# A change to a kernel

A Trainium2 kernel in raw Bass. Each change is traced through the code before it is run; then its result is given, and at the end why.

## The inputs

From the reference program:

~~~python
kernel_name = 'mk_prb_d2_jaxref_r4_139f95'
~~~

The reference program's inputs, by name, type and shape:

~~~text
L0_attn_x: float32 [4, 1024, 256]
L0_attn_W_qkv: float32 [256, 768]
L0_attn_b_qkv: float32 [768]
L0_attn_W_out: float32 [256, 256]
L0_attn_b_out: float32 [256]
L0_ffn_Wq: float32 [256, 256]
L0_ffn_routers: float32 [255, 256]
L0_ffn_leaf_keys: float32 [256, 256]
L0_ffn_leaf_values: float32 [256, 256]
L0_ffn_Wout_w: float32 [256, 256]
L0_ffn_Wout_b: float32 [256]
L1_attn_W_kqv: float32 [256, 768]
L1_attn_b_kqv: float32 [768]
L1_attn_W_o: float32 [256, 256]
L1_attn_b_o: float32 [256]
L1_ffn_router_w: float32 [256, 8]
L1_ffn_gate_w: float32 [8, 256, 256]
L1_ffn_up_w: float32 [8, 256, 256]
L1_ffn_down_w: float32 [8, 256, 256]
L1_ffn_shared_gate_w: float32 [256, 512]
L1_ffn_shared_up_w: float32 [256, 512]
L1_ffn_shared_down_w: float32 [512, 256]
~~~

## The kernel

This version passes the check below. Parts that the changes do not touch are left out, as marked.

~~~python
from contextlib import ExitStack
import concourse.bass as bass
from concourse import mybir
F32 = mybir.dt.float32
BF16 = mybir.dt.bfloat16
F32R = mybir.dt.float32r
ACT = mybir.ActivationFunctionType
ALU = mybir.AluOpType
AX = mybir.AxisListType
P = 128
B, T, D = 4, 1024, 256
N = B * T
NT = N // P
TB = T // P
KD = D // P
H, DK = 16, 16
NODE = 255
DEPTH = 8
E, ES = 8, 2
EA = E + ES
FF = 256
C = 512
NC_ = T // C
EPS = 1e-5
SCALE = 1.0 / DK ** 0.5
# ... lines 26 to 28 left out
G4 = 4
NG = H // G4
PAIRS = [(0, 0), (0, 1), (1, 0), (1, 1), (0, 2), (2, 0)]
ROWS = len(PAIRS) * DK
ROWS_M = ROWS + 3
class Steps:
# ... lines 35 to 40 left out
    def enter(self, i, per):
        self.outer.append((self.at, self.n))
        self.at, self.n = self.at + self.n + i * per, 0
    def leave(self, count, per):
        assert self.n == per, (self.n, per)
        self.at, self.n = self.outer.pop()
        self.n += count * per
def spread(main, other):
    merged, k = [], 0
    for i, item in enumerate(main):
        merged.append(item)
        upto = len(other) * (i + 1) // len(main)
        merged += other[k:upto]
        k = upto
    return merged
steps = [(qc, kt) for qc in range(NC_) for kt in range(4 * (qc + 1))]
units = [(hh, i, part) for hh in range(G4) for i in range(TB) for part in range(1 + (i >= 4))]
NS_, NU = len(steps), len(units)
AT = NU // 8
# ... lines 60 to 67 stand in the diff
        for t in range(NS_):
            found = []
            if g + 1 < NG:
                found = [("A", g + 1, u) for u in range(AT * t, min(NU, AT * t + AT))]
                if AT * t < NU <= AT * t + AT:
                    found.append(("N", g + 1, 0))
            more = t + 1 < NS_
            order += found[0:2] + [("S0", g, t + 1)] * more + found[2:3] + [("S1", g, t + 1)] * more
            order += found[3:4] + [("PV", g, t)] + found[4:]
# ... lines 77 to 88 stand in the diff
        back, more = j > 0, j + 1 < TB
        for e in ("K0", "H0", "K0L", "H1", "K1", "H2", "T0", "K1A", "H3", "T1", "H4", "H5", "T1L", "T2",
                  "H6", "H7", "T3", "H8", "H9", "H10"):
            if e[0] == "H":
                order.append((e, j))
            elif e[0] == "K" and back:
                order.append((e, j - 1))
            elif e[0] == "T" and more:
                order.append((e, j + 1))
    return order + [(e, TB - 1) for e in ("K0", "K0L", "K1", "K1A")]
def expert_order():
    order = []
    for q in range(NQ + 2):
        for e, lag in (("G", 0), ("X", 1), ("U", 0), ("D", 2), ("M", 0)):
            if 0 <= q - lag < NQ:
                order.append((e, q - lag))
    return order
ATTENTION, TILES, EXPERTS = attention_order(), tile_order(), expert_order()
BOTH = spread(EXPERTS, TILES)
USES = [e for e in TILES if e[0] in ("T1", "T2", "T3", "K0", "K1")]
TILE_USE = {e: n for n, e in enumerate(USES)}
# ... lines 110 to 115 stand in the diff
def build(nc, x, w_qkv, b_qkv, w_out, b_out0, wq, routersT, leafT, woutT, wout_b, w_kqv, b_kqv, b_kq, w_o,
          b_o, router_w, w_gate, w_up, w_down, out):
    ctx = ExitStack()
    with ctx:
        def sb(name, shape, dt=F32):
            return ctx.enter_context(nc.sbuf_tensor(name, shape, dt))
        xs = sb("xs", [P, NT, D])
        wqkv_r = sb("wqkv_r", [P, 2, KD, 3 * D], F32R)
        rq_r = sb("rq_r", [P, 2, KD, D], F32R)
        wout_r = sb("wout_r", [P, 2, KD, D], F32R)
        lw_r = sb("lw_r", [P, 2, KD, D], F32R)
        wkqv_r = sb("wkqv_r", [P, 2, KD, 3 * D], F32R)
        wo_r = sb("wo_r", [P, 2, KD, D], F32R)
        rw_r = sb("rw_r", [P, 2, KD, E], F32R)
        rw_s = sb("rw_s", [P, KD, E])
# ... lines 131 to 134 left out
        ident = sb("ident", [P, P])
# ... lines 136 to 146 left out
        xbT = sb("xbT", [P, 2, KD, T], F32R)
        nmp = sb("nmp", [P, G4, TB, 2])
        nm = sb("nm", [P, TB, G4])
        nmr = sb("nmr", [P, TB, G4])
        nmb = sb("nmb", [P, TB, G4], BF16)
        ns = sb("ns", [P, TB, 3, G4])
        rc = sb("rc", [P, G4, G4])
        LG = sb("LG", [P, TB, E])
        LP = sb("LP", [P, TB, E])
        CMB = sb("CMB", [P, TB, E])
# ... lines 157 to 164 left out
        free, pieces = [0], []
        def take(shape, dt=F32, rows=P):
            words = 1
            for n in shape:
                words *= n
            if dt == BF16:
                words //= 2
            pieces.append(nc.alloc_sbuf_tensor_at(f"piece{len(pieces)}", [rows, *shape], dt, offset=base + 4 * free[0]))
            free[0] += (words + 7) // 8 * 8
            assert free[0] <= AREA, free[0]
            return pieces[-1][(slice(None),) * (1 + len(shape))]
# ... lines 176 to 181 stand in the diff
        ctxN = take([TB, D])
        CA = take([C])
        NR = take([T], BF16, rows=3 * G4)
        cT8 = take([T], rows=E)
# ... lines 186 to 192 stand in the diff
        cb = [take([T]) for _ in range(2)]
        SG = [take([C]) for _ in range(2)]
        HS = [take([C]) for _ in range(2)]
        HF = [take([C]) for _ in range(2)]
        h_at = free[0]
        HR = [take([2, C], F32R) for _ in range(4)]
        tiles_at = free[0]
        free[0] = h_at
        YT = take([KD, NC_, C])
        free[0] = tiles_at
        prod = take([H, H, DK])
        qkv = [take([H, 3, DK]) for _ in range(2)]
        gates = [take([D]) for _ in range(2)]
        xn = [take([D]) for _ in range(2)]
        xnT = [take([2, KD, P], F32R) for _ in range(2)]
# ... lines 208 to 211 left out
        ctx0 = [take([H, DK]) for _ in range(2)]
        tree = [take([2 ** l]) for l in range(1, DEPTH)]
        leaf = [take([D // 2, 2]) for _ in range(2)]
        clT = [take([2, 4, P], F32R) for _ in range(2)]
        free[0] = 0
        wq_s, rT_s, lT_s, wwT_s = (take([KD, D]) for _ in range(4))
        wqkv_s, wkqv_s = (take([KD, 3 * D]) for _ in range(2))
        wout_s, wo_s = (take([KD, D]) for _ in range(2))
        eraw = [take([KD, 3 * FF]) for _ in range(2)]
        ehl = [take([2, KD, 3 * FF], F32R) for _ in range(2)]
        assert free[0] <= tiles_at
        free[0] = tiles_at
# ... lines 224 to 226 left out
        PS = ctx.enter_context(nc.psum_tensor("PS", [P, 8, C], F32))
        ACC, TILE = 3, 7
        scr_parts = nc.dram_tensor("scr_parts", (4, P, 3, T), BF16).ap()
        scr_ones = nc.dram_tensor("scr_ones", (3 * G4, T), BF16).ap()
        scr_cmb = nc.dram_tensor("scr_cmb", (EA, T), F32).ap()
        scr_w = nc.dram_tensor("scr_w", (EA, P, 2, KD, 3 * FF), F32).ap()
        s = {name: ctx.enter_context(nc.semaphore(name)) for name in (
            "folds_loaded x_loaded others_loaded w_loaded const_done fold_done high_done low_done brow_loaded "
            "bsum_ready blow_ready bias_ready ones_stored consts_ready eraw0 eraw1 ehigh_done elow_done e_stored0 e_stored1 "
            "d_step p_step "
            "var_ready rstd_ready xn_ready xT_done xhigh_ready xlow_ready half_ready proj1_done "
            "proj2_done qkv_ready tanh_done gate_ready mulp_done part_reduced shifted probs_ready "
# ... lines 239 to 250 stand in the diff
        def W(eng, name, b, per, c):
            if c > 0:
                eng.wait_ge(s[name] if isinstance(name, str) else name, b * per + c)
        block = ctx.enter_context(nc.Block())
        @block.sync
        def _(sp):
            xv = x.rearrange("(n p) d -> p n d", p=P)
            wv = lambda w: w.rearrange("(k p) n -> p k n", p=P)
            row = lambda a: a.rearrange("(o n) -> o n", o=1)
            sp.dma_start(xs[:, 0:TB, :], xv[:, 0:TB, :]).then_inc(s["x_loaded"], 16)
            for dst, src in ((wq_s, wq), (rT_s, routersT), (lT_s, leafT), (wwT_s, woutT)):
                sp.dma_start(dst, wv(src)).then_inc(s["folds_loaded"], 16)
            for o, src in ((0, b_qkv), (3 * D, b_out0), (6 * D, wout_b), (5 * D, b_o)):
                sp.dma_start(braw[:, o:o + src.shape[0]], row(src)).then_inc(s["brow_loaded"], 16)
            sp.dma_start(braw[:, 4 * D:5 * D], row(b_kqv)[:, 2 * D:3 * D]).then_inc(s["brow_loaded"], 16)
            for dst, src in ((wqkv_s, w_qkv), (wout_s, w_out), (wkqv_s, w_kqv), (wo_s, w_o), (rw_s[:, :, :], router_w)):
                sp.dma_start(dst, wv(src)).then_inc(s["w_loaded"], 16)
            sp.dma_start(bkq[:, :], b_kq).then_inc(s["w_loaded"], 16)
            sp.wait_ge(s["consts_ready"], 1)
            sp.dma_start(scr_ones, NR).then_inc(s["ones_stored"], 16)
            for c in range(NC_):
                sp.dma_start(scr_cmb[E:EA, c * C:(c + 1) * C], plain_ones).then_inc(s["ones_stored"], 16)
            for e in range(EA + 1):
                if e < EA:
                    if e >= 2:
                        sp.wait_ge(s["elow_done"], e - 1)
                    for o, w in enumerate((w_gate, w_up, w_down)):
                        sp.dma_start(eraw[e % 2][:, :, o * FF:(o + 1) * FF], wv(w[e])).then_inc(eraw_loaded[e % 2], 16)
                if e == 1:
                    for i in range(1, B):
                        sp.dma_start(xs[:, i * TB:(i + 1) * TB, :], xv[:, i * TB:(i + 1) * TB, :]).then_inc(s["others_loaded"], 16)
                if e >= 1:
                    sp.wait_ge(s["elow_done"], e)
                    sp.dma_start(scr_w[e - 1], ehl[(e - 1) % 2].bitcast(F32)).then_inc(e_stored[(e - 1) % 2], 16)
            def attention(b):
                def store_parts(n):
                    W(sp, "parts_ready", b, 8, 4 * n + 4)
                    for blk in KQ_ORDER[2 * n:2 * n + 2]:
                        sp.dma_start(scr_parts[blk], parts[:, blk, :, :]).then_inc(s["parts_stored"], 16)
# ... lines 290 to 308 stand in the diff
                store_parts(1)
# ... lines 310 to 319 stand in the diff
                sp.dma_start(cb[slot], src).then_inc(ec[slot], 16)
            def experts(b):
                W(sp, "pv_done", b, NG * NS_, NG * NS_)
                W(sp, "cmb_stored", b, 16, 16)
                for e in range(2):
                    load_cb(e, e)
                for e in range(2, EA):
                    W(sp, "hf_ready", b, NQ, 4 * (e - 1))
                    load_cb(e, e % 2)
                W(sp, "y_added", b, TB, TB)
                ov = out.rearrange("(b n p) d -> b p n d", p=P, b=B)
                sp.dma_start(ov[bass.ds(b, 1), :, :, :].rearrange("o p n d -> p (o n) d"),
                             xs[:, bass.ds(b * TB, TB), :]).then_inc(s["stored"], 16)
            for slot in range(2):
                sp.wait_ge(e_stored[slot], 16 * (EA // 2))
            with sp.Fori(0, B - 1) as b:
# ... lines 336 to 339 left out
            sp.wait_ge(s["stored"], B * 16)
        @block.gpsimd
        def _(pool):
            G = nc.gpsimd
            step = Steps(pool, s["p_step"])
            step.did(G.memset(ident[:, :], 0.0))
            step.did(G.affine_select(out=ident[:, :], in_=ident[:, :], compare_op=ALU.not_equal, fill=1.0,
                                     base=0, pattern=[[-1, P]], channel_multiplier=1))
            G.memset(NR, 1.0)
# ... lines 349 to 358 left out
            G.tensor_scalar(identb[:, :], ident[:, :], 1.0, None, ALU.mult).then_inc(s["const_done"], 1)
# ... lines 360 to 363 left out
            def tile(kind, j, bt):
# ... lines 365 to 368 left out
                if h < len(SHARE):
# ... lines 370 to 373 left out
                    i = G.tensor_tensor(prod[:, a:z, :, :], q[:, a:z, :].unsqueeze(2).to_broadcast([P, z - a, H, DK]),
                                        k.unsqueeze(1).to_broadcast([P, z - a, H, DK]), ALU.mult)
# ... lines 376 to 378 left out
                for l in levels:
# ... lines 380 to 387 left out
                    to = leaf[sl] if l == DEPTH - 1 else tree[l].rearrange("p (n c) -> p n c", c=2)
                    step.did(G.tensor_tensor(to[:, :, 1], tree[l - 1], g[:, m - 1:2 * m - 1], ALU.mult))
                    i = G.tensor_tensor(to[:, :, 0], tree[l - 1], to[:, :, 1], ALU.subtract)
# ... lines 391 to 394 left out
                if 6 <= h < 6 + len(SHARE):
# ... lines 396 to 399 left out
                    i = G.tensor_tensor(prod[:, a:z, :, :], prob[:, a:z, :].unsqueeze(2).to_broadcast([P, z - a, DK, H]),
                                        v.rearrange("p g d -> p d g").unsqueeze(1).to_broadcast([P, z - a, DK, H]), ALU.mult)
                    if h - 6 == len(SHARE) - 1:
                        i.then_inc(s["mulp_done"], 1)
            def expert(kind, q, b):
                if kind != "M":
# ... lines 406 to 421 left out
            def both(b, events):
                for kind, n in events:
                    if kind[0] in "THK":
                        tile(kind, n, b + 1)
                    else:
                        expert(kind, n, b)
            def start(b):
# ... lines 429 to 435 stand in the diff
            pool.wait_ge(s["blow_ready"], 1)
            G.dma_start(bias_r[1:2, :], blow.bitcast(F32)).then_inc(s["bias_ready"], 16)
            power(1, 0)
            for kind, j in TILES:
                tile(kind, j, 0)
            per = TB * (1 + 2 * (DEPTH - 2) + 1)
            for slot in range(2):
# ... lines 443 to 454 left out
        def _(dve):
            V = nc.vector
            step = Steps(dve, s["d_step"])
            def low(to, whole, high):
                return V.tensor_tensor(to, whole, high.bitcast(F32), ALU.subtract)
            def norm_stats(tile0, sl, first=0):
                lo = sl * TB
                V.memset(pause[:, :], 0.0)
                for j in range(first, TB):
                    i = V.bn_stats(st[:, lo + j, :], xs[:, tile0 + j, :])
# ... lines 465 to 469 left out
                V.tensor_scalar(var[:, lo:lo + TB], mv[:, lo:lo + TB, 1], EPS, None, ALU.add).then_inc(s["var_ready"], 1)
# ... lines 471 to 475 left out
            V.tensor_tensor(braw[:, 3 * D:4 * D], braw[:, 3 * D:4 * D], braw[:, 6 * D:7 * D], ALU.add).then_inc(s["bsum_ready"], 1)
            dve.wait_ge(s["high_done"], 1)
            low(blow, braw[:, 0:6 * D], bias_r[0:1, :]).then_inc(s["blow_ready"], 1)
            for n, (r, w) in enumerate(((wqkv_r, wqkv_s), (wout_r, wout_s), (wkqv_r, wkqv_s), (wo_r, wo_s), (rw_r, rw_s[:, :, :]))):
                dve.wait_ge(s["high_done"], n + 2)
                low(r[:, 1, :, :], w, r[:, 0, :, :])
            dve.wait_ge(s["high_done"], 7)
            low(rq_r[:, 1, :, :], PS[:, 0:2, 0:D], rq_r[:, 0, :, :])
            low(lw_r[:, 1, :, :], PS[:, 2:4, 0:D], lw_r[:, 0, :, :]).then_inc(s["low_done"], 1)
            def tile(kind, j, bt):
                sl = j % 2
                q, k, v = (qkv[sl][:, :, i, :] for i in range(3))
                def scores(a, z):
                    return V.tensor_tensor(prod[:, a:z, :, :], q[:, a:z, :].unsqueeze(2).to_broadcast([P, z - a, H, DK]),
                                           k.unsqueeze(1).to_broadcast([P, z - a, H, DK]), ALU.mult)
                def values(a, z):
                    return V.tensor_tensor(prod[:, a:z, :, :], prob[:, a:z, :].unsqueeze(2).to_broadcast([P, z - a, DK, H]),
                                           v.rearrange("p g d -> p d g").unsqueeze(1).to_broadcast([P, z - a, DK, H]), ALU.mult)
                def summed(a, z):
                    return V.tensor_reduce(att[:, a:z, :], prod[:, a:z, :, :], AX.X, ALU.add)
                if kind == "T0":
                    W(dve, "xT_done", bt, TB, j - 1)
                    V.tensor_scalar(xn[sl], xs[:, bt * TB + j, :], mv[:, j, 0:1], rstd[:, j:j + 1],
                                    ALU.subtract, ALU.mult).then_inc(s["xn_ready"], 1)
                elif kind == "T1L":
                    W(dve, "xhigh_ready", bt, TB, j + 1)
                    i = low(xnT[sl][:, 1, :, :], PS[:, TILE, 0:D].rearrange("p (k t) -> p k t", k=KD), xnT[sl][:, 0, :, :])
                    i.then_inc(s["xlow_ready"], 1)
                elif kind == "H0":
                    W(dve, "qkv_ready", bt, TB, j + 1)
                    step.did(scores(*OWN[0]))
                elif kind == "H1":
                    step.did(scores(*OWN[1]))
                elif kind == "H2":
                    summed(*OWN[0])
                elif kind == "H3":
                    summed(*OWN[1])
                elif kind in ("H4", "H10"):
# ... lines 514 to 517 left out
                    if kind == "H10":
                        W(dve, "backT_done", bt, TB, j - 1)
                        V.tensor_tensor(ctx0[sl], att, mx.unsqueeze(2).to_broadcast([P, H, DK]), ALU.mult).then_inc(s["ctx_ready"], 1)
                elif kind == "H5":
                    step.did(V.tensor_reduce(mx, att, AX.X, ALU.max))
                    V.tensor_tensor(att, att, mx.unsqueeze(2).to_broadcast([P, H, H]), ALU.subtract).then_inc(s["shifted"], 1)
                elif kind == "H6":
                    W(dve, "probs_ready", bt, TB, j + 1)
                    step.did(V.tensor_reduce(sums, prob, AX.X, ALU.add))
                    V.reciprocal(mx, sums)
                    if j > 0:
                        V.bn_stats(st[:, TB + j - 1, :], xs[:, bt * TB + (j - 1), :])
                    step.did(values(*OWN[0]))
                elif kind == "H7":
                    step.did(values(*OWN[1]))
                elif kind == "H8":
                    summed(*OWN[0])
                elif kind == "H9":
                    summed(*OWN[1])
                elif kind == "K0L":
                    W(dve, "chigh_ready", bt, TB, j + 1)
                    i = low(clT[sl][:, 1, :, :], PS[:, TILE, :].rearrange("p (k t) -> p k t", k=4), clT[sl][:, 0, :, :])
                    i.then_inc(s["clow_ready"], 1)
                elif kind == "K1A":
                    W(dve, "out_done", bt, TB, j + 1)
                    V.tensor_tensor(xs[:, bt * TB + j, :], PS[:, TILE, 0:D], xs[:, bt * TB + j, :], ALU.add).then_inc(s["x2_done"], 1)
            def expert(kind, q, b):
                if kind == "M":
# ... lines 546 to 549 left out
                elif kind == "X":
                    W(dve, "hhigh_ready", b, NQ, q + 1)
                    low(HR[q % 4][:, 1, :], HF[q % 2], HR[q % 4][:, 0, :]).then_inc(s["hlow_ready"], 1)
            def both(b, events):
# ... lines 554 to 558 left out
                for j in range(TB):
                    W(dve, "yT_done", b, TB, j + 1)
                    V.tensor_tensor(xs[:, b * TB + j, :], PS[:, j % 2, 0:D], xs[:, b * TB + j, :], ALU.add).then_inc(s["y_added"], 1)
            def attention(b, more):
# ... lines 563 to 565 left out
                for j in range(TB):
                    W(dve, "lnT_done", b, TB, j - 1)
                    V.tensor_scalar(xn2[j % 2][:, :], xs[:, b * TB + j, :], mv[:, TB + j, 0:1], rstd[:, TB + j:TB + j + 1],
# ... lines 569 to 572 left out
                for u in range(8):
                    blk, c = KQ_ORDER[u // 2], u % 2
                    to = [parts[:, blk, p, c * C:(c + 1) * C] for p in range(3)]
                    W(dve, "kq_evac", b, 8, u + 1)
                    step.did(V.tensor_copy(to[0], XF[u % 2]))
                    step.did(V.tensor_tensor(RR, XF[u % 2], to[0], ALU.subtract))
                    step.did(V.tensor_copy(to[1], RR))
                    V.tensor_tensor(to[2], RR, to[1], ALU.subtract).then_inc(s["parts_ready"], 1)
                    if u < 7:
                        W(dve, "parts_ready", b, 8, u + 1)
                for kind, g, u in ATTENTION:
                    if kind == "A":
                        hh, i, part = units[u]
                        w = min(C, (i + 1) * P - part * C)
                        W(dve, "a_scored", b, NG * NU, g * NU + u + 1)
                        V.tensor_reduce(nmp[:, hh, i, part:part + 1], PS[:, u % 2, 0:w], AX.X, ALU.max).then_inc(s["a_maxed"], 1)
                    elif kind == "N":
                        W(dve, "a_maxed", b, NG * NU, (g + 1) * NU)
                        W(dve, "nsT_done", b, 2 * NG, 2 * g)
# ... lines 592 to 598 left out
                        V.tensor_tensor(ns[:, :, 2, :], nmr[:, :, :], nmb[:, :, :], ALU.subtract).then_inc(s["ns_ready"], 1)
                    elif kind == "STATS":
                        if more:
                            norm_stats((b + 1) * TB, 0)
                    elif kind == "R":
# ... lines 604 to 608 left out
                        step.did(V.tensor_reduce(lsum[:, :], LP[:, :, :], AX.X, ALU.add))
# ... lines 610 to 618 left out
                            i = V.match_replace(out=CMB[:, j, :], in_to_replace=rep8[:, j, :], in_values=LP[:, j, :], imm_value=0.0)
                        step.did(i)
                        V.tensor_tensor(CMB[:, :, :], LP[:, :, :], CMB[:, :, :], ALU.subtract).then_inc(s["cmb_ready"], 1)
                    elif kind == "CT":
                        k = 2 * g + u
                        W(dve, "ctxT_done", b, 2 * NG, k + 1)
                        got = PS[:, 2, :].rearrange("p (q h e) -> p q h e", q=4, h=G4)
                        step.did(V.reciprocal(rc[:, :, :], got[:, :, :, DK]))
# ... lines 627 to 646 stand in the diff
                tile(kind, j, 0)
                if i in marks:
                    e = marks.index(i)
                    dve.wait_ge(s["ehigh_done"], e + 1)
                    low(ehl[e % 2][:, 1, :, :], eraw[e % 2], ehl[e % 2][:, 0, :, :]).then_inc(s["elow_done"], 1)
            dve.wait_ge(s["others_loaded"], 16 * (B - 1))
            for slot in range(2):
                dve.wait_ge(e_stored[slot], 16 * (EA // 2))
            per = 4 + 8 * 3 + NG * 5 + 7 + 2 * NG + 6 * TB
# ... lines 656 to 664 left out
        def _(act):
            A = nc.scalar
            def tile(kind, j, bt):
                sl = j % 2
                if kind == "T1":
                    W(act, "xT_done", bt, TB, j + 1)
                    W(act, "proj2_done", bt, TB, j - 1)
                    A.copy(xnT[sl][:, 0, :, :], PS[:, TILE, 0:D].rearrange("p (k t) -> p k t", k=KD)).then_inc(s["xhigh_ready"], 1)
                elif kind == "T2":
# ... lines 674 to 677 left out
                    A.copy(t[:, 0:C], PS[:, TILE, :]).then_inc(s["half_ready"], 1)
                elif kind == "T3":
                    W(act, "proj2_done", bt, TB, j + 1)
                    t = qkv[sl].rearrange("p h c d -> p (h c d)")
                    A.copy(t[:, C:3 * D], PS[:, TILE, 0:3 * D - C]).then_inc(s["qkv_ready"], 1)
                    W(act, "leaf_ready", bt, TB, j - 1)
                    A.activation(gates[sl][:, 0:NODE], PS[:, TILE, D:D + NODE], ACT.Tanh, scale=0.5).then_inc(s["tanh_done"], 1)
                    W(act, "tanh_done", bt, TB, j + 1)
                    A.activation(gates[sl][:, 0:NODE], gates[sl][:, 0:NODE], ACT.Copy, scale=0.5, bias=0.5).then_inc(s["gate_ready"], 1)
                elif kind == "H5":
                    W(act, "shifted", bt, TB, j + 1)
                    W(act, "ctx_ready", bt, TB, j)
                    A.activation(prob, att, ACT.Exp, scale=SCALE).then_inc(s["probs_ready"], 1)
                elif kind == "K0":
                    W(act, "backT_done", bt, TB, j + 1)
                    W(act, "out_done", bt, TB, j - 1)
                    A.copy(clT[sl][:, 0, :, :], PS[:, TILE, :].rearrange("p (k t) -> p k t", k=4)).then_inc(s["chigh_ready"], 1)
            def expert(kind, q, b):
                if kind == "G":
                    W(act, "gu_done", b, 2 * NQ, 2 * q + 1)
                    W(act, "hs_ready", b, NQ, q - 1)
                    A.activation(SG[q % 2], PS[:, (2 * q) % 3, :], ACT.Silu).then_inc(s["silu_done"], 1)
                elif kind == "X":
                    W(act, "hf_ready", b, NQ, q + 1)
                    W(act, "y_done", b, NQ, q - 3)
                    A.copy(HR[q % 4][:, 0, :], HF[q % 2]).then_inc(s["hhigh_ready"], 1)
            def both(b, events):
# ... lines 705 to 710 left out
                A.copy(YT[:, 0, :, :], PS[:, ACC:ACC + 2, :])
                A.copy(YT[:, 1, :, :], PS[:, ACC + 2:ACC + 4, :]).then_inc(s["y_evac"], 1)
            def attention(b):
                for j in range(TB):
                    W(act, "lnT_done", b, TB, j + 1)
                    A.copy(xbT[:, 0, :, j * P:(j + 1) * P], PS[:, 4 + j % 2, 0:D].rearrange("p (k t) -> p k t", k=KD)).then_inc(s["bhigh_ready"], 1)
                for u in range(8):
                    W(act, "kq_done", b, 8, u + 1)
                    W(act, "parts_ready", b, 8, u - 1)
                    blk = KQ_ORDER[u // 2]
                    A.activation(XF[u % 2], PS[:, u % 4, :], ACT.Identity, bias=bkq[:, blk:blk + 1]).then_inc(s["kq_evac"], 1)
                for j in range(TB):
                    W(act, "v_done", b, TB, j + 1)
                    if j == 0:
                        W(act, "aug_ready", b, 1, 1)
# ... lines 726 to 740 stand in the diff
                    elif kind in ("S0", "S1"):
                        w, p = q_span(*steps[u])[1], int(kind[1])
                        if p == 0:
                            W(act, "pv_done", b, NG * NS_, g * NS_ + u - 1)
                        W(act, "s_scored", b, 2 * NG * NS_, 2 * (g * NS_ + u) + p + 1)
                        A.activation(PT[u % 2][:, 2 * p:2 * p + 2, 0:w], PS[:, 3 + 2 * p:5 + 2 * p, 0:w], ACT.Exp,
                                     scale=SCALE).then_inc(s["p_ready"], 1)
                    elif kind == "CE":
                        k = 2 * g + u
# ... lines 750 to 759 stand in the diff
            for r, w in ((wqkv_r, wqkv_s), (wout_r, wout_s), (wkqv_r, wkqv_s), (wo_r, wo_s), (rw_r, rw_s[:, :, :])):
                A.copy(r[:, 0, :, :], w).then_inc(s["high_done"], 1)
            act.wait_ge(s["fold_done"], 1)
            A.copy(rq_r[:, 0, :, :], PS[:, 0:2, 0:D])
            A.copy(lw_r[:, 0, :, :], PS[:, 2:4, 0:D]).then_inc(s["high_done"], 1)
            marks = [i for i, e in enumerate(TILES) if e[0] in ("H0", "H7")][:EA]
            for i, (kind, j) in enumerate(TILES):
                tile(kind, j, 0)
                if i in marks:
# ... lines 769 to 772 left out
                    A.copy(ehl[e % 2][:, 0, :, :], eraw[e % 2]).then_inc(s["ehigh_done"], 1)
# ... lines 774 to 781 left out
        def _(pe):
            M = nc.tensor
            def three(to, left, right, start, stop=True, blocks=range(KD)):
                passes = [(k, a, z) for k in blocks for a, z in ((0, 0), (0, 1), (1, 0))]
                for n, (k, a, z) in enumerate(passes):
                    last = M.matmul(to, left(a, k), right(z, k), start=start and n == 0, stop=stop and n + 1 == len(passes))
                return last
            def bias(to, at, n):
                M.matmul(to, ones_r[:, :], bias_r[:, at:at + n], start=True, stop=False)
            pe.wait_ge(s["folds_loaded"], 64)
            for bank, left, right in ((0, wq_s, rT_s), (2, lT_s, wwT_s)):
                for m in range(KD):
                    for k in range(KD):
                        last = M.matmul(PS[:, bank + m, 0:D], left[:, k, m * P:(m + 1) * P], right[:, k, :], start=k == 0, stop=k == KD - 1)
            last.then_inc(s["fold_done"], 1)
# ... lines 797 to 801 left out
            def tile(kind, j, bt):
# ... lines 803 to 808 left out
                if kind == "T1":
                    W(pe, "xn_ready", bt, TB, j + 1)
                    for k in range(KD):
                        last = M.transpose(PS[:, TILE, k * P:(k + 1) * P], xn[sl][:, k * P:(k + 1) * P], ident[:, :])
                    last.then_inc(s["xT_done"], 1)
                elif kind in ("T2", "T3"):
                    left = lambda a, k: xnT[sl][:, a, k, :]
                    if kind == "T2":
                        W(pe, "xlow_ready", bt, TB, j + 1)
                        bias(PS[:, TILE, :], BQKV, C)
                        three(PS[:, TILE, :], left, lambda z, k: wqkv_r[:, z, k, 0:C], False).then_inc(s["proj1_done"], 1)
                    else:
                        bias(PS[:, TILE, 0:D], BQKV + C, D)
                        three(PS[:, TILE, 0:D], left, lambda z, k: wqkv_r[:, z, k, C:3 * D], False)
                        three(PS[:, TILE, D:2 * D], left, lambda z, k: rq_r[:, z, k, :], True).then_inc(s["proj2_done"], 1)
                elif kind == "K0":
# ... lines 825 to 827 left out
                    for k in range(4):
                        a = (c, lf)[k // 2]
                        last = M.transpose(PS[:, TILE, k * P:(k + 1) * P], a[:, k % 2 * P:(k % 2 + 1) * P], ident[:, :])
                    last.then_inc(s["backT_done"], 1)
                elif kind == "K1":
                    W(pe, "clow_ready", bt, TB, j + 1)
                    to = PS[:, TILE, 0:D]
                    bias(to, BOUT, D)
                    three(to, lambda a, k: clT[sl][:, a, k, :], lambda z, k: wout_r[:, z, k, :], False, stop=False)
                    three(to, lambda a, k: clT[sl][:, a, 2 + k, :], lambda z, k: lw_r[:, z, k, :], False).then_inc(s["out_done"], 1)
            def expert(kind, q, b):
                v, f = divmod(q, 2)
                e, c = divmod(v, 2)
                if kind in ("G", "U"):
# ... lines 842 to 847 left out
                    three(PS[:, n % 3, :], lambda a, k: ww[e % 2][:, a, k, o:o + P], lambda z, k: xbT[:, z, k, c * C:(c + 1) * C],
                          True).then_inc(s["gu_done"], 1)
                elif kind == "D":
                    W(pe, "hlow_ready", b, NQ, q + 1)
                    for m in range(KD):
                        last = three(PS[:, ACC + 2 * m + c, :], lambda a, k: ww[e % 2][:, a, k, 2 * FF + m * P:2 * FF + (m + 1) * P],
                                     lambda z, k: HR[q % 4][:, z, :], e == 0 and f == 0, stop=e == EA - 1 and f == 1, blocks=[f])
                    last.then_inc(s["y_done"], 1)
            def both(b, events):
# ... lines 857 to 862 left out
                for j in range(TB):
                    W(pe, "y_added", b, TB, j - 1)
                    for m in range(KD):
                        last = M.transpose(PS[:, j % 2, m * P:(m + 1) * P], YT[:, m, j // 4, (j % 4) * P:(j % 4 + 1) * P], ident[:, :])
                    last.then_inc(s["yT_done"], 1)
            def attention(b):
                for j in range(TB):
                    W(pe, "ln_ready", b, TB, j + 1)
                    W(pe, "blow2_ready", b, TB, j - 1)
                    for k in range(KD):
                        last = M.transpose(PS[:, 4 + j % 2, k * P:(k + 1) * P], xn2[j % 2][:, k * P:(k + 1) * P], ident[:, :])
                    last.then_inc(s["lnT_done"], 1)
                for u in range(8):
# ... lines 876 to 879 left out
                    three(PS[:, u % 4, :], lambda a, k: wkqv_r[:, a, k, m * P:(m + 1) * P], lambda z, k: xbT[:, z, k, c * C:(c + 1) * C],
                          True).then_inc(s["kq_done"], 1)
                for j in range(TB):
                    W(pe, "v_evac", b, TB, j - 1)
                    left = lambda a, k: xbT[:, a, k, j * P:(j + 1) * P]
                    to = PS[:, 4 + j % 2, 0:D]
                    bias(to, BV, D)
                    three(to, left, lambda z, k: wkqv_r[:, z, k, 2 * D:3 * D], False)
# ... lines 888 to 900 stand in the diff
                                        start=True, stop=not diag)
# ... lines 902 to 908 stand in the diff
                            if c == 1:
                                W(pe, "nr_ready", b, 2 * NG, 2 * g + 1)
# ... lines 911 to 917 stand in the diff
                            W(pe, "cmbT_ready", b, 2, c)
                            for j in range(4):
                                last = M.transpose(PS[0:E, 2, j * P:(j + 1) * P], CMB[:, 4 * c + j, :], ident[:, :])
                            last.then_inc(s["cmbT_done"], 1)
                    elif kind in ("S0", "S1"):
                        qc, kt = steps[u]
# ... lines 924 to 930 stand in the diff
                            last = M.matmul(PS[:, 3 + hh, 0:w], K[0:ROWS_M, hh, kt * P:(kt + 1) * P], Q[0:ROWS_M, hh, q0:q0 + w],
                                            start=True, stop=not diag)
                            if diag:
                                last = M.matmul(PS[:, 3 + hh, 0:P], identb[:, :], mask_t[:, :], start=False, stop=True)
                        last.then_inc(s["s_scored"], 1)
                    elif kind == "PV":
                        qc, kt = steps[u]
                        q0, w = q_span(qc, kt)
                        W(pe, "p_ready", b, 2 * NG * NS_, 2 * (g * NS_ + u) + 2)
                        if kt == 0:
                            W(pe, "c_evac", b, 2 * NG, 2 * g + qc)
                            if g == 0:
                                W(pe, "v_evac", b, TB, TB)
                        for hh in range(G4):
                            last = M.matmul(PS[32 * hh:32 * hh + 32, 7, q0 - qc * C:q0 - qc * C + w], vaug[:, kt, g * G4 + hh, :],
                                            PT[u % 2][:, hh, 0:w], start=kt == 0, stop=kt == 4 * qc + 3)
                        last.then_inc(s["pv_done"], 1)
                    elif kind == "CT":
                        k = 2 * g + u
                        W(pe, "c_evac", b, 2 * NG, k + 1)
                        W(pe, "cn_done", b, 2 * NG, k)
                        W(pe, "nr_ready", b, 2 * NG, 2 * min(NG, g + 1 + u))
                        W(pe, "cmbT_ready", b, 2, 2)
# ... lines 954 to 973 stand in the diff
            with pe.Fori(0, B - 1) as b:
                attention(b)
                both(b, BOTH)
            attention(B - 1)
            both(B - 1, EXPERTS)
def kernel(**inputs):
    import numpy as np
# ... lines 981 to 983 left out
    blocks = lambda w: np.stack([w[:, i * FF:(i + 1) * FF] for i in range(ES)])
    laid = {
        "x": a["L0_attn_x"].reshape(N, D),
        "w_qkv": a["L0_attn_W_qkv"], "b_qkv": a["L0_attn_b_qkv"],
        "w_out": a["L0_attn_W_out"], "b_out0": a["L0_attn_b_out"],
        "wq": a["L0_ffn_Wq"], "routersT": np.pad(a["L0_ffn_routers"].T, ((0, 0), (0, 1))), "leafT": a["L0_ffn_leaf_values"].T,
        "woutT": a["L0_ffn_Wout_w"].T, "wout_b": a["L0_ffn_Wout_b"],
        "w_kqv": a["L1_attn_W_kqv"], "b_kqv": a["L1_attn_b_kqv"],
        "b_kq": a["L1_attn_b_kqv"][:2 * D].reshape(4, P).T,
# ... lines 993 to 1000 left out
    out = nc.dram_tensor("out_0", (N, D), F32, kind="ExternalOutput").ap()
    build(nc, *aps, out)
    r = run_bass_kernel_spmd(nc, [{f"in_{k}": v for k, v in laid.items()}], core_ids=[0])
    return r.results[0]["out_0"].reshape(B, T, D)
~~~

## The check

Each version is built for the chip and then run in the instruction-level simulator with its race detector on. The run must end, and the outputs must be finite and agree with the reference within bounds. A version can fail by a data race, a semaphore race, a deadlock, NaN or inf, wrong values, a read of memory that it has not written, or a refusal by the build. The simulator fills memory that was never written with NaN and refuses most reads of bytes that still belong to an earlier tile.

## Change 1, to the kernel above

~~~diff
--- before.py
+++ after.py
@@ -60,8 +60,12 @@
 KQ_ORDER = [0, 2, 1, 3]
 NV = NC_ * EA
 NQ = 2 * NV
+def outputs(first, end):
+    return [(e, 0, j - lag) for j in range(first, end + 1) for e, lag in (("O1", 0), ("O3", 1), ("O2", 0), ("O4", 1))
+            if first <= j - lag < end]
 def attention_order():
-    order = [("A", 0, u) for u in range(NU)] + [("N", 0, 0), ("R", 0, 0)]
+    order = [("A", 0, u) for u in range(NU)] + [("N", 0, 0), ("NT", 0, 0), ("R", 0, 0)]
+    early = outputs(0, TB // 2)
     pending = None
     for g in range(NG):
         order += [("S0", g, 0), ("S1", g, 0)]
@@ -77,12 +81,19 @@
             if pending:
                 order.append(pending)
                 pending = None
+            if AT * (t - 1) < NU <= AT * t and g + 1 < NG:
+                order.append(("NT", g + 1, 0))
+            if g + 1 == NG and t >= 5:
+                order += early[:3]
+                del early[:3]
             if t + 1 == NS_ or steps[t + 1][0] != steps[t][0]:
                 order.append(("CE", g, steps[t][0]))
                 pending = ("CT", g, steps[t][0])
             if g == 0 and t == 0:
                 order.append(("STATS", 0, 0))
-    return order + [pending]
+            if g == 0 and t == 2:
+                order.append(("RT", 0, 0))
+    return order + early + [pending] + outputs(TB // 2, TB)
 def tile_order():
     order = [(e, 0) for e in ("T0", "T1", "T1L", "T2", "T3")]
     for j in range(TB):
@@ -110,6 +121,8 @@
 LAST_READ = {"T1": "xlow_ready", "T2": "half_ready", "T3": "tanh_done", "K0": "clow_ready", "K1": "x2_done"}
 OWN = [(HP, HP + (H - HP + 1) // 2), (HP + (H - HP + 1) // 2, H)]
 SHARE = [(h, min(HP, h + 2)) for h in range(0, HP, 2)]
+def half_bank(u):
+    return slice(u % 2 * D, u % 2 * D + D)
 def q_span(qc, kt):
     first = max(qc * C, kt * P)
     return first, (qc + 1) * C - first
@@ -176,6 +189,13 @@
         parts = take([4, 3, T], BF16)
         QS = [take([G4, T], BF16) for _ in range(2)]
         KS = [take([G4, T], BF16) for _ in range(2)]
+        rest_at, free[0] = free[0], 0
+        QS.append(take([G4, T], BF16))
+        KS.append(take([G4, T], BF16))
+        assert free[0] <= 4 * 3 * T // 2
+        free[0] = 4 * 3 * T // 2 + G4 * T // 2
+        cT = [take([2, KD, P], F32R) for _ in range(2)]
+        free[0] = rest_at
         pt_at = free[0]
         PT = [take([G4, C]) for _ in range(2)]
         vaug = take([TB, H, 32])
@@ -186,7 +206,6 @@
         free[0] = pt_at
         XF = [take([C]) for _ in range(2)]
         RR = take([C])
-        cT = [take([2, KD, P], F32R) for _ in range(2)]
         free[0] = 0
         ww = [take([2, KD, 3 * FF], F32R) for _ in range(2)]
         assert free[0] <= 3 * 4 * T // 2
@@ -239,12 +258,12 @@
             "leaf_ready ctx_ready backT_done chigh_ready clow_ready out_done x2_done "
             "aug_ready ln_ready lnT_done bhigh_ready blow2_ready kq_done kq_evac parts_ready "
             "parts_stored v_done v_evac lshifted lprobs_ready cmb_ready cmbT_done cmbT_ready "
-            "cmb_stored stack0 stack1 neg0 neg1 a_scored a_maxed ns_ready nsT_done nr_ready "
+            "cmb_stored stack0 stack1 stack2 neg0 neg1 neg2 a_scored a_maxed ns_ready nsT_done nr_ready "
             "s_scored p_ready pv_done c_evac ctxT_done cn_done woT_done wohigh_ready wolow_ready "
             "wo_done wo_added "
             "ew0 ew1 ec0 ec1 gu_done silu_done hs_ready hf_ready hhigh_ready hlow_ready y_done "
             "y_evac yT_done y_added stored").split()}
-        stack, neg = [s["stack0"], s["stack1"]], [s["neg0"], s["neg1"]]
+        stack, neg = [s["stack0"], s["stack1"], s["stack2"]], [s["neg0"], s["neg1"], s["neg2"]]
         eraw_loaded = [s["eraw0"], s["eraw1"]]
         e_stored = [s["e_stored0"], s["e_stored1"]]
         ew, ec = [s["ew0"], s["ew1"]], [s["ec0"], s["ec1"]]
@@ -290,19 +309,19 @@
                 def load_stack(g):
                     if g % 2 == 0:
                         W(sp, "parts_stored", b, 64, 32 * (g // 2) + 32)
-                    W(sp, "pv_done", b, NG * NS_, NS_ * (g - 1))
+                    W(sp, "pv_done", b, NG * NS_, NS_ * (g - 2))
                     p0 = (g % 2) * G4 * DK
                     for dst, base, side in ((KS, 0, 1), (QS, 2, 0)):
                         for r, pair in enumerate(PAIRS):
                             src = scr_parts[base + g // 2, p0:p0 + G4 * DK, pair[side], :]
-                            sp.dma_start(dst[g % 2][r * DK:(r + 1) * DK, :, :],
-                                         src.rearrange("(h d) t -> d h t", d=DK)).then_inc(stack[g % 2], 16)
-                    if g < 2:
+                            sp.dma_start(dst[g % 3][r * DK:(r + 1) * DK, :, :],
+                                         src.rearrange("(h d) t -> d h t", d=DK)).then_inc(stack[g % 3], 16)
+                    if g < 3:
                         sp.dma_start(KS[g][ROWS:ROWS_M, :, :], scr_ones.rearrange("(p h) t -> p h t", h=G4)).then_inc(stack[g], 16)
                 def load_neg(g):
                     W(sp, "nr_ready", b, 2 * NG, 2 * g + 2)
                     for p in range(3):
-                        sp.dma_start(QS[g % 2][ROWS + p:ROWS + p + 1, :, :], NR[p * G4:(p + 1) * G4, :]).then_inc(neg[g % 2], 16)
+                        sp.dma_start(QS[g % 3][ROWS + p:ROWS + p + 1, :, :], NR[p * G4:(p + 1) * G4, :]).then_inc(neg[g % 3], 16)
                 store_parts(0)
                 load_stack(0)
                 load_stack(1)
@@ -310,10 +329,10 @@
                 load_neg(0)
                 W(sp, "cmbT_ready", b, 2, 2)
                 sp.dma_start(scr_cmb[0:E, :], cT8).then_inc(s["cmb_stored"], 16)
+                load_stack(2)
                 load_neg(1)
-                load_stack(2)
+                load_stack(3)
                 load_neg(2)
-                load_stack(3)
                 load_neg(3)
             def load_cb(e, slot):
                 src = scr_cmb[bass.ds(e, 1), :].partition_broadcast(P).rearrange("p o t -> p (o t)")
@@ -429,7 +448,7 @@
                 W(pool, "ln_ready", b, TB, 1)
                 rest(0)
                 G.memset(vaug[:, :, :, DK:32], 1.0).then_inc(s["aug_ready"], 1)
-                W(pool, "parts_stored", b, 64, 64)
+                W(pool, "pv_done", b, NG * NS_, 3 * NS_)
                 rest(1)
                 for e in range(2):
                     load_weights(e)
@@ -627,20 +646,17 @@
                         V.tensor_tensor(ctxN[:, 4 * u:4 * u + 4, g * G4 * DK:(g + 1) * G4 * DK].rearrange("p q (h d) -> p q h d", d=DK),
                                         got[:, :, :, 0:DK], rc[:, :, :].unsqueeze(3).to_broadcast([P, 4, G4, DK]),
                                         ALU.mult).then_inc(s["cn_done"], 1)
-                for j in range(TB):
-                    W(dve, "wohigh_ready", b, TB, j + 1)
-                    low(cT[j % 2][:, 1, :, :], PS[:, 2 + j % 2, 0:D].rearrange("p (k t) -> p k t", k=KD),
-                        cT[j % 2][:, 0, :, :]).then_inc(s["wolow_ready"], 1)
-                    if j >= 1:
-                        wo_add(b, j - 1)
-                wo_add(b, TB - 1)
+                    elif kind == "O2":
+                        W(dve, "wohigh_ready", b, TB, u + 1)
+                        low(cT[u % 2][:, 1, :, :], PS[:, 0, half_bank(u)].rearrange("p (k t) -> p k t", k=KD),
+                            cT[u % 2][:, 0, :, :]).then_inc(s["wolow_ready"], 1)
+                    elif kind == "O4":
+                        W(dve, "wo_done", b, TB, u + 1)
+                        V.tensor_tensor(xs[:, b * TB + u, :], PS[:, 1, half_bank(u)], xs[:, b * TB + u, :], ALU.add).then_inc(s["wo_added"], 1)
             def low_xb(b, j):
                 W(dve, "bhigh_ready", b, TB, j + 1)
                 t = slice(j * P, (j + 1) * P)
                 low(xbT[:, 1, :, t], PS[:, 4 + j % 2, 0:D].rearrange("p (k t) -> p k t", k=KD), xbT[:, 0, :, t]).then_inc(s["blow2_ready"], 1)
-            def wo_add(b, j):
-                W(dve, "wo_done", b, TB, j + 1)
-                V.tensor_tensor(xs[:, b * TB + j, :], PS[:, 4 + j % 2, 0:D], xs[:, b * TB + j, :], ALU.add).then_inc(s["wo_added"], 1)
             dve.wait_ge(s["rstd_ready"], 1)
             marks = [i for i, e in enumerate(TILES) if e[0] in ("H1", "H8")][:EA]
             for i, (kind, j) in enumerate(TILES):
@@ -726,15 +742,16 @@
                     A.copy(vaug[:, j, :, 0:DK], PS[:, 4 + j % 2, 0:D].rearrange("p (h d) -> p h d", d=DK))
                     A.copy(LG[:, j, :], PS[:, 4 + j % 2, D:D + E]).then_inc(s["v_evac"], 1)
                 for kind, g, u in ATTENTION:
-                    if kind == "N":
+                    if kind == "NT":
                         for c in range(2):
                             W(act, "nsT_done", b, 2 * NG, 2 * g + c + 1)
-                            if c == 0:
-                                W(act, neg[(g - 1) % 2], b, 96, 48 * ((g - 1) // 2 + 1))
+                            if c == 0 and g > 0:
+                                W(act, neg[g - 1], b, 48 * (1 + (g == 1)), 48)
                             A.copy(NR[:, c * C:(c + 1) * C], PS[0:3 * G4, 2, :]).then_inc(s["nr_ready"], 1)
                     elif kind == "R":
                         W(act, "lshifted", b, 1, 1)
                         A.activation(LP[:, :, :], LP[:, :, :], ACT.Exp).then_inc(s["lprobs_ready"], 1)
+                    elif kind == "RT":
                         for c in range(2):
                             W(act, "cmbT_done", b, 2, c + 1)
                             A.copy(cT8[:, c * C:(c + 1) * C], PS[0:E, 2, :]).then_inc(s["cmbT_ready"], 1)
@@ -750,10 +767,10 @@
                         W(act, "pv_done", b, NG * NS_, g * NS_ + (4 if u == 0 else NS_))
                         W(act, "ctxT_done", b, 2 * NG, k)
                         A.copy(CA, PS[:, 7, :]).then_inc(s["c_evac"], 1)
-                for j in range(TB):
-                    W(act, "woT_done", b, TB, j + 1)
-                    W(act, "wo_done", b, TB, j - 1)
-                    A.copy(cT[j % 2][:, 0, :, :], PS[:, 2 + j % 2, 0:D].rearrange("p (k t) -> p k t", k=KD)).then_inc(s["wohigh_ready"], 1)
+                    elif kind == "O1":
+                        W(act, "woT_done", b, TB, u + 1)
+                        W(act, "wo_done", b, TB, u - 1)
+                        A.copy(cT[u % 2][:, 0, :, :], PS[:, 0, half_bank(u)].rearrange("p (k t) -> p k t", k=KD)).then_inc(s["wohigh_ready"], 1)
             act.wait_ge(s["bsum_ready"], 1)
             A.copy(bias_r[0:1, :], braw[:, 0:6 * D]).then_inc(s["high_done"], 1)
             act.wait_ge(s["w_loaded"], 6 * 16)
@@ -888,13 +905,13 @@
                     three(PS[:, 4 + j % 2, D:D + E], left, lambda z, k: rw_r[:, z, k, :], True).then_inc(s["v_done"], 1)
                 W(pe, "kq_evac", b, 8, 8)
                 for kind, g, u in ATTENTION:
-                    Q, K = QS[g % 2], KS[g % 2]
+                    Q, K = QS[g % 3], KS[g % 3]
                     if kind == "A":
                         hh, i, part = units[u]
                         w = min(C, (i + 1) * P - part * C)
                         if u == 0:
                             n = 16 * 2 * len(PAIRS)
-                            W(pe, stack[g % 2], b, 2 * n + 16, n * (g // 2 + 1) + 16)
+                            W(pe, stack[g % 3], b, n + 16 + n * (g % 3 == 0), n + 16 + n * (g == 3))
                         W(pe, "a_maxed", b, NG * NU, g * NU + u - 1)
                         diag = (i + 1) * P - part * C <= C
                         last = M.matmul(PS[:, u % 2, 0:w], Q[0:ROWS, hh, i * P:(i + 1) * P], K[0:ROWS, hh, part * C:part * C + w],
@@ -902,7 +919,7 @@
                         if diag:
                             last = M.matmul(PS[:, u % 2, w - P:w], identb[:, :], mask_n[:, :], start=False, stop=True)
                         last.then_inc(s["a_scored"], 1)
-                    elif kind == "N":
+                    elif kind == "NT":
                         W(pe, "ns_ready", b, NG, g + 1)
                         W(pe, "cn_done", b, 2 * NG, 2 * (g - 1) + 1)
                         for c in range(2):
@@ -911,7 +928,7 @@
                             for j in range(4):
                                 last = M.transpose(PS[0:3 * G4, 2, j * P:(j + 1) * P], ns[:, 4 * c + j, :, :].rearrange("p a h -> p (a h)"), ident[:, :])
                             last.then_inc(s["nsT_done"], 1)
-                    elif kind == "R":
+                    elif kind == "RT":
                         W(pe, "cmb_ready", b, 1, 1)
                         W(pe, "nr_ready", b, 2 * NG, 2)
                         for c in range(2):
@@ -924,7 +941,7 @@
                         q0, w = q_span(qc, kt)
                         p = int(kind[1])
                         if u == 0 and p == 0:
-                            W(pe, neg[g % 2], b, 96, 48 * (g // 2 + 1))
+                            W(pe, neg[g % 3], b, 48 * (1 + (g % 3 == 0)), 48 * (g // 3 + 1))
                         W(pe, "p_ready", b, 2 * NG * NS_, 2 * (g * NS_ + u) + p - 1)
                         for hh in (2 * p, 2 * p + 1):
                             diag = q0 == kt * P
@@ -954,20 +971,18 @@
                         for j in range(4):
                             last = M.transpose(PS[:, 2, j * P:(j + 1) * P], CA[:, j * P:(j + 1) * P], ident[:, :])
                         last.then_inc(s["ctxT_done"], 1)
-                W(pe, "cn_done", b, 2 * NG, 2 * NG)
-                for j in range(TB + 1):
-                    if j < TB:
-                        W(pe, "wolow_ready", b, TB, j - 1)
+                    elif kind == "O1":
+                        W(pe, "cn_done", b, 2 * NG, 2 * (NG - 1) + 1 + u // 4)
+                        W(pe, "wolow_ready", b, TB, u - 1)
                         for k in range(KD):
-                            last = M.transpose(PS[:, 2 + j % 2, k * P:(k + 1) * P], ctxN[:, j, k * P:(k + 1) * P], ident[:, :])
+                            last = M.transpose(PS[:, 0, half_bank(u)][:, k * P:(k + 1) * P], ctxN[:, u, k * P:(k + 1) * P], ident[:, :])
                         last.then_inc(s["woT_done"], 1)
-                    if j > 0:
-                        i = j - 1
-                        W(pe, "wolow_ready", b, TB, i + 1)
-                        W(pe, "wo_added", b, TB, i - 1)
-                        to = PS[:, 4 + i % 2, 0:D]
+                    elif kind == "O3":
+                        W(pe, "wolow_ready", b, TB, u + 1)
+                        W(pe, "wo_added", b, TB, u - 1)
+                        to = PS[:, 1, half_bank(u)]
                         bias(to, BO, D)
-                        three(to, lambda a, k: cT[i % 2][:, a, k, :], lambda z, k: wo_r[:, z, k, :], False).then_inc(s["wo_done"], 1)
+                        three(to, lambda a, k: cT[u % 2][:, a, k, :], lambda z, k: wo_r[:, z, k, :], False).then_inc(s["wo_done"], 1)
                 W(pe, "wo_added", b, TB, TB)
             for kind, j in TILES:
                 tile(kind, j, 0)
~~~

### Trace

1. Hunks in order.
- `outputs`/`attention_order`: new events NT, RT, O1 to O4; `early` is interleaved into g=3 from t=5.
- `half_bank(u)`: columns `u%2*256` to +256 of one bank.
- SBUF: a third QS/KS at word 0, over `parts`; `cT` moved to word 8192.
- `stack2`, `neg2` added.
- `load_stack`/`load_neg`: slot g%3, pv_done wait, order of loads.
- Pool: waits `pv_done` 36 instead of `parts_stored` 64.
- DVE O2 reads bank 0, O4 reads bank 1.
- ACT: NT, RT split off; O1 copies from bank 0.
- PE: g%3, new counts, O1 transposes into bank 0, O3 writes bank 1.

2. Constants. NS_ = 4+8 = 12, NU = 4·12 = 48, AT = 6, NG = 4. N(g+1) is appended where `AT*t < 48 <= AT*t+6`, t=7. NT(g+1) where `AT*(t-1) < 48 <= AT*t`, t=8. Each of NT 0..3 appears once, after its N.

3. Layout in words. `parts` 0..6143; QS0 6144, QS1 8192, KS0 10240, KS1 12288. QS2 takes 0..2047, KS2 2048..4095, and 4096 ≤ 6144 holds. `cT` starts at 6144+2048 = 8192, two pieces of 2·2·128 = 512 words, 8192..9215, inside QS1. Does cT clobber live Q? QS1 now serves g=1 only. First cT write is ACT O1(0), at g=3, t=5, after `woT_done`; PE issued that transpose after all matmuls of g=1, and the Trainium skill (PSUM) says matmuls complete in program order. In the next batch `load_stack(1)` writes QS1 again; SP has by then waited `y_added` TB, which follows the O events. No overlap in time.

4. `load_stack(2)` over `parts`. g%2 == 0 gives `parts_stored` ≥ 32·1+32 = 64, all four stores that read `parts`. The DVE writes of `parts` precede those stores via `parts_ready`. The pv_done wait is 12·0, skipped. Closed by the 64.

5. `load_stack(3)` into slot 0: waits pv_done 12·1, the end of g=0, whose S matmuls read QS0/KS0 before PV(0,11). `load_neg(3)` follows on SP and waits nr_ready 8.

6. Stack counts, n = 192. stack0 per batch: 192+16 (g=0) +192 (g=3) = 400; PE uses per = 192+16+192 = 400, waits 208 for g=0 and 400 for g=3. stack1 and stack2: 208 each with `g < 3` adding the ones rows; per 208, wait 208. Can load 3 fill the 208? It is issued after pv_done 12, which follows that wait. Consistent.

7. Neg counts. neg0 gets g=0 and g=3: 96 per batch; neg1, neg2: 48. PE: per `48*(1+(g%3==0))`, value 48, 48, 48, 96 for g=0..3. ACT before overwriting NR at NT(g): neg[g-1]; g=1 per 96 value 48, g=2 and g=3 per 48 value 48. For g=0 the earlier batch's load_neg(3) was consumed by PE at S0(3,0), ahead of nsT_done. All match.

8. Deadlock from moving RT? SP order: load_neg(0), wait cmbT_ready 2, stack 2, neg 1, stack 3, neg 2, neg 3. RT sits after t=2 of g=0; it needs cmb_ready (DVE R, early) and nr_ready 2 (NT 0). S0(0,0) needs only neg0, loaded before the cmbT wait. CT(0,0) at t=4 needs cmbT_ready 2, given by RT earlier. CT(g,0) waits nr_ready 2(g+1): NT(g), already done. CT(g,1) waits 2(g+2): NT(g+1) at t=8 of g, earlier than the pending CT. A(2,0) in g=1 needs stack2, loaded after RT. A(3,0) needs stack 3, after load_neg(1) (nr_ready 4, t=8 of g=0) and pv_done 12. No cycle. Bank 2: NT(g+1) waits cn_done 2g+1, the DVE read of CT(g,0); RT waits nr_ready 2. Ordered.

9. Pool's new wait. `ww[0]` spans words 0..3071, `ww[1]` 3072..6143, over QS2/KS2, last read by g=2. pv_done 36 is the end of g=2, so the wait covers them. `rest` and `load_weights` are left out.

10. Order of `early`: outputs(0,4) = O1(0) O2(0) | O1(1) O3(0) O2(1) O4(0) | O1(2) O3(1) O2(2) O4(1) | O1(3) O3(2) O2(3) O4(2) | O3(3) O4(3), 16 events. Three per t: t=5 O1(0) O2(0) O1(1); t=6 O3(0) O2(1) O4(0); t=7 O1(2) O3(1) O2(2); done by t=10. O1(u) waits cn_done 7+u//4: 7 is CT(3,0), placed at t=4; 8 is the last CT, before outputs(4,8). ctxN is written before it is read. Banks 0 and 1 formerly held A scores; A(3,·) ended in g=2 and cn_done 7 comes later on DVE than those reduces.

11. Bank 0 sharing. In the passing code the transposes alternated banks `2 + j % 2`, and `wolow_ready` j−1 freed the same bank. Now both halves are in bank 0. PE O1(1) writes `PS[:, 0, 256:512]`, all 128 partitions, after `cn_done` 7 and `W(pe, "wolow_ready", b, TB, u - 1)` with u−1 = 0, which is skipped at c ≤ 0. Readers of columns 0:256: ACT O1(0) after woT_done 1, DVE O2(0) after wohigh_ready 1. Is PE O1(1) held behind them? At t=5 the PE stream is O1(0) then O1(1) directly, O2 being DVE only. Nothing stands between. So PE writes bank 0 just as ACT is released to read bank 0. The Trainium skill (PSUM) states that two engines on one bank × quadrant collide even on disjoint columns, and that guarding must go by bank, not address. Unordered on every schedule; a middle trip repeats it: O1(2) waits wolow_ready 1 only, but O3(0) sits before it waiting 1 as well, so O2(1)'s read of 256:512 is not ordered with the write to 0:256.

12. Bank 1. O3(1) waits wo_added 0, skipped; it waits wolow_ready 2, from O2(1), which stands before O4(0) on DVE. So PE writes `PS[:, 1, 256:512]` while DVE O4(0) reads 0:256: a second bank conflict. Besides, `bias(..., start=True)` clears written-bits over the whole bank, but group O3(0) is complete by then and data is kept, so values are not harmed by that. Byte-level order holds: O3(2) waits wo_added 1, O1(2) waits wolow_ready 1, ACT O1(2) waits wo_done 1 before overwriting cT[0].

13. xs updates in O4: xs tile u is read earlier by the DVE layer-norm; norm_stats reads the next batch's tiles. The final `wo_added` TB wait is kept on PE. The expert G matmuls into banks 0..2 come after it.

14. Weighing. Counts, layout and wait graph close. The first fault met is step 11: in batch 0, g=3, t=5, PE's O1(1) transposes into bank 0 with no order against ACT's copy and DVE's subtract from the other half of bank 0; step 12 follows shortly after. The bytes are disjoint, so a detector working by address alone would let this through; one working by bank reports it. The expected result is a PSUM bank conflict reported as a data race.

Verdict before the run: it fails with a data race (chance of passing: 17 in 100).

### Result

The version failed with a data race.

~~~text
PsumBankConflict: PSUM bank conflict (core 0): Activation READ(PS) and the earlier PE WRITE(PS) both use PSUM bank 0, partitions 0-31, and nothing orders them: the earlier instruction is PE instruction #1332 and engine Activation is only synchronized with PE instructions through #1330.
Prior Instruction I-9864 :  PE Matmult out=[dt.float32@PS_set+384:[[4096, 128], [1, 128]]] in=[dt.float32@ident_set:[[128, 128], [1, 128]], dt.float32@piece12_61_set+384:[[2048, 128], [1, 128]]] start_tensor_calc=True stop_tensor_calc=True is_transpose=True tile_size=(128, 128) tile_position=(0, 0)  update:S[woT_done]++1
Current Instruction I-6172 : ACT TensorCopy wait:S[woT_done]>=R[Activation_tmp_5566] out=[dt.float32r@piece7_56_set:[[512, 128], [1, 256]]] in=[dt.float32@PS_set:[[4096, 128], [1, 256]]]  update:S[wohigh_ready]++1
~~~

## Trying a fix

Step 11 found it: PE #1332, writing `PS_set+384`, is `O1(1)`'s second transpose; Activation, ordered only through #1330, reads `O1(0)`'s half of bank 0. Waiting for the preceding tile's readers keeps the overlap within banks 0 and 1. Step 12's bank 1 needs the same one-tile correction.

~~~diff
--- before.py
+++ after.py
@@ -974,5 +974,5 @@
                     elif kind == "O1":
                         W(pe, "cn_done", b, 2 * NG, 2 * (NG - 1) + 1 + u // 4)
-                        W(pe, "wolow_ready", b, TB, u - 1)
+                        W(pe, "wolow_ready", b, TB, u)
                         for k in range(KD):
                             last = M.transpose(PS[:, 0, half_bank(u)][:, k * P:(k + 1) * P], ctxN[:, u, k * P:(k + 1) * P], ident[:, :])
@@ -980,5 +980,5 @@
                     elif kind == "O3":
                         W(pe, "wolow_ready", b, TB, u + 1)
-                        W(pe, "wo_added", b, TB, u - 1)
+                        W(pe, "wo_added", b, TB, u)
                         to = PS[:, 1, half_bank(u)]
                         bias(to, BO, D)
~~~

`O1(u)` now follows `O2(u-1)`, itself after the ACT copy through `wohigh_ready`; `O3(u)` follows `O4(u-1)`. Both awaited events stand earlier in `outputs`, so the waits close no cycle, and the counts per batch stay TB. No storage is added. What remains is a fault beyond g=3, t=5 or in later batches, such as reuse of QS1 and `cT`, whose order holds in the printed waits. Chance of passing: 90 in 100.

The patched version passed the check.

The run confirms that the two waits together clear the reported conflict, and it shows no later fault in the simulator; the patched version was not run on a chip. The patch cures the fault and keeps `early` inside g=3. It gives up the overlap of one tile's transposes or projection with reads of the preceding tile's half. The `wo_added` edit was not tested alone.

## Why change 1 failed

The rule is in the message and in the Trainium skill, "PSUM — Partial Sum Buffer": two engines on one bank × quadrant at the same time collide even on disjoint columns; the run ends with status 1004 and colliding reads mostly return wrong data. Before the change, transposes alternated banks `2 + j % 2` and projections `4 + j % 2`, so a wait for tile j−2's reader freed the whole bank about to be written. A chip would be harmed whenever the accesses overlap in time (not run).

The trace in hindsight. Step 11 decided it. Step 8's "CT(g,1) waits 2(g+2)" is false for g=3: `min(NG, g + 1 + u)` caps that wait at 8, which NT(3) supplies, and there is no NT(4). Its conclusion of no cycle is not affected.

Step 9 rested on left-out `rest` and `load_weights`; the patched version's pass shows no fault there. The doubt in step 14, whether the detector works by address or by bank, is settled: by bank and partitions. The message does not report the bank 1 conflict of step 12; the patched version orders those accesses too.

To carry over. When a PSUM double buffer is moved from two banks into two column halves of one bank, recheck every wait by bank × quadrant: the PE write of trip u must be ordered with the ScalarE and VectorE reads of trip u−1 in the same quadrants, here by a wait for the last of them, since a wait for trip u−2 frees only the columns.
